# A change to a kernel

A Trainium2 kernel in raw Bass. Each change is traced through the code before it is run; then its result is given, and at the end why.

## The inputs

From the reference program:

~~~python
kernel_name = 'mk_metaformer_d2_conv_nhwc256_r4_8f92ba'
~~~

The reference program's inputs, by name, type and shape:

~~~text
x: float32 [4, 16, 16, 64]
L0_conv_Wq: float32 [64, 64]
L0_conv_Wk: float32 [64, 64]
L0_conv_Wv: float32 [64, 64]
L0_conv_w_lr: float32 [64]
L0_conv_w_forget: float32 [64]
L0_conv_w_eta: float32 [64]
L0_conv_w1_0: float32 [64, 128]
L0_conv_w2_0: float32 [128, 64]
L0_conv_w1_1: float32 [64, 128]
L0_conv_w2_1: float32 [128, 64]
L0_ffn_Wr: float32 [64, 8]
L0_ffn_br: float32 [8]
L0_ffn_ln_g: float32 [8, 64]
L0_ffn_ln_b: float32 [8, 64]
L0_ffn_W1: float32 [8, 64, 256]
L0_ffn_b1: float32 [8, 256]
L0_ffn_W2: float32 [8, 256, 64]
L0_ffn_b2: float32 [8, 64]
L1_conv_w1: float32 [1, 1, 64, 16]
L1_conv_b1: float32 [1, 1, 1, 16]
L1_conv_w2: float32 [3, 3, 64, 16]
L1_conv_b2: float32 [1, 1, 1, 16]
L1_conv_w3: float32 [1, 1, 64, 1]
L1_conv_b3: float32 [1, 1, 1, 1]
L1_ffn_U_i: float32 [64, 64]
L1_ffn_V_i: float32 [64, 64]
L1_ffn_b_i: float32 [64]
L1_ffn_U_f: float32 [64, 64]
L1_ffn_V_f: float32 [64, 64]
L1_ffn_b_f: float32 [64]
L1_ffn_U_c: float32 [64, 64]
L1_ffn_V_c: float32 [64, 64]
L1_ffn_b_c: float32 [64]
L1_ffn_U_o: float32 [64, 64]
L1_ffn_V_o: float32 [64, 64]
L1_ffn_b_o: float32 [64]
~~~

## The kernel

This version passes the check below. Parts that the changes do not touch are left out, as marked.

~~~python
from contextlib import ExitStack
import concourse.bass as bass
from concourse import mybir
import numpy as np
F32 = mybir.dt.float32
ALU = mybir.AluOpType
ACT = mybir.ActivationFunctionType
AX = mybir.AxisListType.X
B, T, C, D = 4, 16, 16, 64
DE = 128
NTOK = B * T * C
NT = NTOK // 128
E, H, HC = 8, 256, 2
W = 16
S = W * W
PADW = W + 2
KAPPA = 0.044715
RT2PI = float(np.sqrt(2.0 / np.pi))
LSTM_UN = 32
FILL, FILL_N = 4, 512
AFTER = (10, 10, 10, 4, 0)
BUSY = (12, 1, 2, 1, 2, 2, 6, 2, 3, 1, 0, 0)
MEM_UN = 4
TP = T + MEM_UN
def wide(ap, n):
    return bass.AP(ap.tensor, ap.offset, [*ap.ap, [0, n]])
def mid(ap, n):
    return bass.AP(ap.tensor, ap.offset, [ap.ap[0], [0, n], *ap.ap[1:]])
def build(nc, i_, out):
    with ExitStack() as ctx:
        def sb(name, shape):
            return ctx.enter_context(nc.sbuf_tensor(name, shape, F32))
        names = {}
        def sem(name):
            if name not in names:
                names[name] = ctx.enter_context(nc.semaphore(name))
            return names[name]
        bk = ctx.enter_context(nc.psum_tensor("bk", [128, 8, 512], F32))
        ident = sb("ident", [128, 128])
        wqkv = sb("wqkv", [128, 3 * D])
        wgate = sb("wgate", [128, 3])
# ... lines 42 to 48 left out
        w1 = sb("w1", [D + 1, E, H])
        w1g = sb("w1g", [128, E, H])
        w2 = sb("w2", [128, E, HC, D])
        b2 = sb("b2", [E, D])
        c1p = sb("c1p", [D + 1, 4, D + 1])
        c1last = sb("c1last", [D + 1, D + 1])
# ... lines 55 to 61 left out
        xs = sb("xs", [128, NT, D])
# ... lines 63 to 79 left out
        KK = sb("KK", [128, NT, 2 * D])
        QV = sb("QV", [128, NT, 2 * D])
# ... lines 82 to 89 left out
        def part(base, n, k):
            return mem[:, base:base + n * k].rearrange("p (n k) -> p n k", n=n)
        WB = B * 2 * DE
        P = part(0, B, 2 * DE)
        M = part(WB, B, 2 * DE)
        Me = part(2 * WB, B, 2 * DE)
        Pf = part(3 * WB, B, 2 * DE)
        Q = part(4 * WB, B, 2 * DE)
# ... lines 98 to 118 left out
        FW = sb("FW", [128, 2 * DE])
        g0F = KK[:, :, :].rearrange("p n c -> p (n c)")
        g1F = QV[:, :, :].rearrange("p n c -> p (n c)")
        h1F = qksq[:, :, :].rearrange("p n c -> p (n c)")
        XT = KK
        x2A = sb("x2A", [128, NTOK])
        t1T = sb("t1T", [128, NTOK])
        L = sb("L", [128, NT, E])
        L2 = sb("L2", [128, NT, E])
        eq = sb("eq", [128, NT, E])
        cum = sb("cum", [128, NT, E])
        pick1 = sb("pick1", [128, NT, E])
        pick2 = sb("pick2", [128, NT, E])
        m1 = sb("m1", [128, NT])
        m2 = sb("m2", [128, NT])
        md = sb("md", [128, NT])
        p1 = sb("p1", [128, NT])
        p2 = sb("p2", [128, NT])
        W8 = sb("W8", [128, NT, E])
        W8T = sb("W8T", [E, NTOK])
        hT = sb("hT", [128, E, HC, NTOK // 2])
        yw = [sb(f"yw{n}", [128, E, D]) for n in range(2)]
        ysum = sb("ysum", [128, NT, D])
        c1a = sb("c1a", [D + 1, D + 1])
        c1b = sb("c1b", [D + 1, D + 1])
        xcT = x2A[0:D + 1]
        img = [sb(f"img{n}", [128, PADW, PADW]) for n in range(2)]
        zim = [sb(f"zim{n}", [128, PADW, PADW]) for n in range(2)]
        rz = [sb(f"rz{n}", [128, S]) for n in range(2)]
        sc0 = sb("sc0", [128, NT, D + 1])
        b3n = sb("b3n", [128, 1])
        A3 = part(3 * WB - NT * D, NT, D)
        scanned = part(3 * WB, NT, D + 1)
        prod = part(4 * WB, NT, D + 1)
        t3T = part(0, S + 2 * LSTM_UN, B)[0:D + 1]
        hring = sb("hring", [D + 1, LSTM_UN, B])
        hist = part((S + 2 * LSTM_UN) * B, S + LSTM_UN, B)[0:D]
        lvh = sb("lvh", [D + 1, 3, D])
        gp = sb("gp", [D, B, 3])
        og = sb("og", [D, B])
        cs = [sb(f"cs{n}", [D, B, 3]) for n in range(2)]
        warm = sb("warm", [1, 2])
        idle = ctx.enter_context(nc.sbuf_tensor("idle", [128, 128 + FILL_N], mybir.dt.bfloat16))
        def inner(t):
            return t[:, 1:1 + W, 1:1 + W]
        block = ctx.enter_context(nc.Block())
        @block.sync
        def _(sp):
            sp.dma_start(xs[:, :, :], i_["x"]).then_inc(sem("ld_x"), 16)
            for dst, key, s in ((ident[:, :], "ident", "ld_id"), (wqkv[:, :], "wqkv", "ld_a"), (wgate[:, :], "wgate", "ld_a"),
                                (gaff[:, :], "gaff", "ld_g"), (gsel[:, :, :], "gsel", "ld_g"), (memw[:, :], "memw", "ld_m"),
                                (lng[:, :], "lng", "ld_w1"), (lnb[:, :], "lnb", "ld_w1"), (w1[:, :, :], "w1", "ld_w1"),
                                (w2[:, :, :, :], "w2", "ld_w2"), (b2[:, :], "b2", "ld_w2"),
                                (wr[D:128, :], "wr", "ld_r"), (br[:, :], "br", "ld_r"), (notfirst[:, :], "notfirst", "ld_r"),
                                (c1p[:, :, :], "c1p", "ld_c1"), (c1last[:, :], "c1last", "ld_c1"),
# ... lines 174 to 177 left out
            sp.wait_ge(sem("x_done"), 1)
            sp.dma_start(out, xs[:, :, :]).then_inc(sem("stored"), 16)
            sp.wait_ge(sem("stored"), 16)
        @block.gpsimd
        def _(pool):
            nc.gpsimd.memset(idle[:, :], 0.0)
            nc.gpsimd.memset(xnT[:, :], 0.0).then_inc(sem("idle"), 1)
            for t in (*kcur, h1T, dT, dh1T):
                nc.gpsimd.memset(t[:, :, :], 0.0)
# ... lines 187 to 193 left out
            for t in (*img, *zim):
                nc.gpsimd.memset(t[:, :, :], 0.0)
            nc.gpsimd.memset(qq[:, :], 0.0)
            nc.gpsimd.memset(warm[:, :], 0.0).then_inc(sem("cleared"), 1)
            def prefetch(t, n):
                nc.gpsimd.tensor_copy(kcur[n][:, :, 0:C], kview(kk, t))
                nc.gpsimd.tensor_copy(vcur[n][:, :, :], kview(vT, t))
                nc.gpsimd.tensor_copy(gcur[n][:, :, :], gates[:, :, :, bass.ds(t, 1)].rearrange("p g b o -> p g (b o)"))
                nc.gpsimd.tensor_copy(lrcur[n][:, :], lrtok[:, bass.ds(t, 1)]).then_inc(sem("pre"), 1)
            def kview(tile, t, lo=0):
                return tile[lo:128, :, bass.ds(t * C, C)]
            pool.wait_ge(sem("cleared"), 1)
            pool.wait_ge(sem("gates"), 5)
            pool.wait_ge(sem("kkT_a"), 2)
            pool.wait_ge(sem("kkT_v"), 2)
            prefetch(0, 0)
            with nc.gpsimd.Fori(0, T, MEM_UN) as i:
                for u in range(MEM_UN):
                    t = i + u
                    n = u % 2
                    pool.wait_ge(sem("pre"), t + 1)
                    pool.wait_ge(sem("m_new"), t + 1)
                    nc.gpsimd.tensor_tensor(Me[:, :, :], M[:, :, :], wide(gcur[n][:, 0, :], 2 * DE), ALU.mult)
                    nc.gpsimd.tensor_tensor(Pf[:, :, :], P[:, :, :], wide(gcur[n][:, 1, :], 2 * DE),
                                            ALU.mult).then_inc(sem("decayed"), 1)
                    pool.wait_ge(sem("decayed"), t + 1)
                    nc.gpsimd.tensor_tensor(Q[:, :, :], Pf[:, :, :], Me[:, :, :], ALU.add).then_inc(sem("Q"), 1)
                    prefetch(t + 1, 1 - n)
            pool.wait_ge(sem("pre"), T + 1)
            nc.gpsimd.memset(h1F[0:D, :], 0.0).then_inc(sem("h1F_zeros"), 1)
            nc.gpsimd.memset(w1g[:, :, :], 0.0)
            nc.gpsimd.memset(x2A[:, :], 0.0).then_inc(sem("zeros"), 1)
            pool.wait_ge(sem("zeros"), 1)
            pool.wait_ge(sem("ld_w1"), 48)
            nc.gpsimd.tensor_tensor(w1g[0:D, :, :], w1[0:D, :, :], wide(lng[:, :], H), ALU.mult).then_inc(sem("w1g"), 1)
            HU = LSTM_UN // 2
            nc.gpsimd.memset(hring[:, :, :], 0.0).then_inc(sem("h_saved"), HU + 1)
            with nc.gpsimd.Fori(0, S, LSTM_UN) as i:
                for u in (0, HU):
                    pool.wait_ge(sem("h_new"), i + (u + HU + 1))
                    nc.gpsimd.tensor_copy(hist[:, bass.ds(i + u, HU), :], hring[0:D, u:u + HU, :]).then_inc(sem("h_saved"), HU)
        @block.tensor
        def _(pe):
            up = ident[64:128, 64:128]
            def busy(count, bank):
                for _ in range(count):
                    nc.tensor.matmul(bk[:, bank, 0:512], idle[:, 0:128], idle[:, 128:128 + 512], start=True, stop=True)
            def keep_busy(place, bank):
                for _ in range(BUSY[place]):
                    nc.tensor.matmul(bk[:, bank, 0:256], idle[:, 0:128], idle[:, 128:128 + 256], start=True, stop=True)
            pe.wait_ge(sem("idle"), 1)
            busy(AFTER[2], 7)
            pe.wait_ge(sem("ld_id"), 16)
            pe.wait_ge(sem("ln"), 1)
            for n in range(NT):
                ins = nc.tensor.transpose(bk[0:D, n // 4, (n % 4) * 128:(n % 4 + 1) * 128], xn[:, n, :], ident[:, :])
                if n % 4 == 3:
                    ins.then_inc(sem("xnT_ps"), 1)
# ... lines 252 to 261 left out
            busy(AFTER[3], 0)
            pe.wait_ge(sem("KK"), 1)
            for n in range(NT):
                ins = nc.tensor.transpose(bk[:, n // 4, (n % 4) * 128:(n % 4 + 1) * 128], KK[:, n, :], ident[:, :])
            ins.then_inc(sem("kkT_ps"), 1)
            pe.wait_ge(sem("QV"), 2)
            for n in range(NT):
                ins = nc.tensor.transpose(bk[:, 4 + n // 4, (n % 4) * 128:(n % 4 + 1) * 128], QV[:, n, :], ident[:, :])
# ... lines 270 to 277 left out
            with nc.tensor.Fori(0, T, MEM_UN) as i:
                for u in range(MEM_UN):
# ... lines 280 to 289 left out
                    nc.tensor.transpose(bk[:, 2, 448:448 + D], kc[0:D, :, :].rearrange("p b c -> p (b c)"),
                                        ident[0:D, 0:D]).then_inc(sem("ktok_ps"), 1)
                    keep_busy(1, 0)
                    pe.wait_ge(sem("g0tok"), t1)
                    nc.tensor.transpose(bk[:, 0, 0:128], g0tok[:, :], ident[:, :]).then_inc(sem("g0T_ps"), 1)
                    for b in range(B):
                        ins = nc.tensor.transpose(bk[:, 3, 256 + b * D:256 + (b + 1) * D], P[D:128, b, 0:DE], up)
# ... lines 297 to 319 left out
                    pe.wait_ge(sem("g1tok"), t1)
                    nc.tensor.transpose(bk[:, 1, 128:256], g1tok[:, :], ident[:, :]).then_inc(sem("g1T_ps"), 1)
                    for b in range(B):
                        ins = nc.tensor.transpose(bk[0:D, 6, b * DE:(b + 1) * DE], P[:, b, DE:DE + D], ident[:, :])
# ... lines 324 to 344 left out
                    def grad21(b):
                        r = slice(32 * b, 32 * b + C)
                        nc.tensor.matmul(bk[:, 4 + b, 192:256], g1tok[r, :], dtok[r, :], start=True, stop=True)
                    grad21(0)
                    pe.wait_ge(sem("da1tok"), t1)
                    nc.tensor.transpose(bk[:, 1, 256:384], da1tok[:, :], ident[:, :]).then_inc(sem("da1T_ps"), 1)
                    grad21(1)
                    grad21(2)
# ... lines 353 to 396 left out
            for n in range(NT):
                if n % 4 == 0:
                    pe.wait_ge(sem("f_g1"), n // 4 + 1)
                nc.tensor.matmul(bk[:, n // 4, (n % 4) * D:(n % 4 + 1) * D], g1F[:, n * 128:(n + 1) * 128], FW[:, DE + D:2 * DE],
                                 start=True, stop=False)
                ins = nc.tensor.matmul(bk[:, n // 4, (n % 4) * D:(n % 4 + 1) * D], h1F[:, n * 128:(n + 1) * 128], ident[:, 64:128],
                                       start=False, stop=True)
                if n % 4 == 3:
                    ins.then_inc(sem("f_y"), 1)
            pe.wait_ge(sem("ld_c1"), 32)
            nc.tensor.matmul(bk[0:D + 1, 2, 0:D + 1], c1p[:, 2, :], c1last[:, :], start=True, stop=True).then_inc(sem("c1_ps"), 1)
# ... lines 408 to 413 left out
            nc.tensor.matmul(bk[0:D + 1, 3, 0:D + 1], c1p[:, 1, :], c1a[:, :], start=True, stop=True).then_inc(sem("c1_ps"), 1)
            pe.wait_ge(sem("c1"), 2)
            nc.tensor.matmul(bk[0:D + 1, 2, 0:D + 1], c1p[:, 0, :], c1b[:, :], start=True, stop=True).then_inc(sem("c1_ps"), 1)
            pe.wait_ge(sem("c1"), 3)
            busy(AFTER[1], 7)
            pe.wait_ge(sem("XT"), 1)
            for n in range(NT):
                ins = nc.tensor.transpose(bk[:, 2 + n // 4, (n % 4) * 128:(n % 4 + 1) * 128], XT[:, n, :], ident[:, :])
                if n % 4 == 3:
                    ins.then_inc(sem("XT_ps"), 1)
            pe.wait_ge(sem("ld_r"), 48)
            pe.wait_ge(sem("t1T"), 2)
            for n in range(NT):
                ins = nc.tensor.matmul(bk[:, 0, n * E:(n + 1) * E], t1T[64:128, n * 128:(n + 1) * 128], wr[64:128, :],
                                       start=True, stop=True)
            ins.then_inc(sem("logit_ps"), 1)
            pe.wait_ge(sem("x2A"), 3)
            pe.wait_ge(sem("ld_w2"), 32)
            def up_proj(hf):
                for e in range(E):
                    for c in range(HC):
                        k = hf * E * HC + e * HC + c
                        if k >= 4:
                            pe.wait_ge(sem("hT"), k - 3)
                        nc.tensor.matmul(bk[:, 4 + k % 4, :], w1g[:, e, c * 128:(c + 1) * 128],
                                         x2A[:, hf * 512:(hf + 1) * 512], start=True, stop=True).then_inc(sem("hid_ps"), 1)
            def down_proj(hf):
                pe.wait_ge(sem("hT"), (hf + 1) * E * HC)
                for j in range(4):
                    n = hf * 4 + j
                    if n >= 2:
                        pe.wait_ge(sem("yw"), n - 1)
                    for e in range(E):
                        for c in range(HC):
                            ins = nc.tensor.matmul(bk[:, 2 + n % 2, e * D:(e + 1) * D], hT[:, e, c, j * 128:(j + 1) * 128],
                                                   w2[:, e, c, :], start=(c == 0), stop=(c == HC - 1))
                    ins.then_inc(sem("y_ps"), 1)
            up_proj(0)
            pe.wait_ge(sem("W8"), 1)
            for n in range(NT):
                ins = nc.tensor.transpose(bk[0:E, n // 4, (n % 4) * 128:(n % 4 + 1) * 128], W8[:, n, :], ident[:, :])
            ins.then_inc(sem("W8T_ps"), 1)
            down_proj(0)
            up_proj(1)
            pe.wait_ge(sem("W8T"), 2)
            for n in range(NT):
                ins = nc.tensor.matmul(bk[:, 0, n * D:(n + 1) * D], W8T[:, n * 128:(n + 1) * 128], b2[:, :],
                                       start=True, stop=True)
            ins.then_inc(sem("yb_ps"), 1)
            down_proj(1)
            pe.wait_ge(sem("ln"), 2)
            for n in range(NT):
                ins = nc.tensor.transpose(bk[0:D, 4 + n // 4, (n % 4) * 128:(n % 4 + 1) * 128], xn[:, n, :], ident[:, :])
                if n % 4 == 3:
                    ins.then_inc(sem("xcT_ps"), 1)
            pe.wait_ge(sem("xcT"), 2)
            for g in range(2):
                for q in range(B):
                    ins = nc.tensor.matmul(bk[32 * q:32 * q + 32, 2 + g, 0:S], c1a[:, 32 * g:32 * g + 32],
                                           xcT[:, q * S:(q + 1) * S], start=True, stop=True)
                ins.then_inc(sem("c1out"), 1)
            def taps(bank, kind, src, first, last):
                for k in range(9):
                    ins = nc.tensor.matmul(bk[:, bank, 0:S], cw[:, kind, k, :], src[:, k // 3:k // 3 + W, k % 3:k % 3 + W],
                                           start=(first and k == 0), stop=(last and k == 8), skip_group_check=True)
                return ins
            pe.wait_ge(sem("ld_cw"), 16)
            pe.wait_ge(sem("img"), 2)
            taps(0, 0, img[0], True, False)
            taps(0, 1, img[1], False, True).then_inc(sem("z_ps"), 1)
            taps(1, 3, img[1], True, False)
            pe.wait_ge(sem("z"), 1)
            taps(0, 2, zim[0], False, True).then_inc(sem("z_ps"), 1)
            pe.wait_ge(sem("z"), 2)
            taps(1, 4, zim[0], False, True).then_inc(sem("z_ps"), 1)
            pe.wait_ge(sem("z"), 3)
            taps(1, 5, zim[1], False, True).then_inc(sem("z_ps"), 1)
            for g in range(2):
                pe.wait_ge(sem("rz"), g + 1)
                for c in range(2):
                    ins = nc.tensor.transpose(bk[:, 2 + g, c * 128:(c + 1) * 128], rz[g][:, c * 128:(c + 1) * 128], ident[:, :])
                ins.then_inc(sem("A3_ps"), 1)
            pe.wait_ge(sem("ln"), 3)
# ... lines 497 to 502 left out
            HU = LSTM_UN // 2
            def inputs_part(par, t):
                for g in range(3):
                    nc.tensor.matmul(bk[0:D, 3 * par + g, 0:HU * B], lu[:, g, :], t3T[:, bass.ds(t, HU), :] if not isinstance(t, int)
                                     else t3T[:, t:t + HU, :], start=True, stop=False, skip_group_check=True)
            inputs_part(0, 0)
            pe.wait_ge(sem("h_saved"), HU + 1)
            with nc.tensor.Fori(0, S, LSTM_UN) as i:
                for u in range(LSTM_UN):
# ... lines 512 to 514 left out
                    for g in range(3):
                        nc.tensor.matmul(bk[0:D, 3 * (u // HU) + g, (u % HU) * B:(u % HU + 1) * B], lvh[:, g, :],
                                         hring[:, (u - 1) % LSTM_UN, :], start=False, stop=True,
                                         skip_group_check=True).then_inc(sem(f"gate{g}_ps"), 1)
                    if u == 1:
                        inputs_part(1, i + HU)
# ... lines 521 to 528 left out
        def _(act):
            def table(f):
                nc.scalar.activation(warm[:, 0:1], warm[:, 1:2], f)
            def root(n):
                act.wait_ge(sem("var"), n)
                nc.scalar.activation(sd[:, :], rs[:, :], ACT.Sqrt).then_inc(sem("std"), 1)
# ... lines 535 to 537 left out
            for n in range(2):
                act.wait_ge(sem("xnT_ps"), n + 1)
                nc.scalar.copy(xnT[0:D, n * 512:(n + 1) * 512], bk[0:D, n, :]).then_inc(sem("xnT"), 1)
            act.wait_ge(sem("qkv_ps"), 4)
            qkv = bk[:, 4:8, 0:384].rearrange("p k (n c) -> p k n c", n=2)
            nc.scalar.activation(qksq[:, :, :].rearrange("p (k n) c -> p k n c", n=2), qkv[:, :, :, 0:2 * D],
                                 ACT.Square).then_inc(sem("qksq"), 1)
            nc.scalar.copy(QV[:, :, D:2 * D].rearrange("p (k n) c -> p k n c", n=2), qkv[:, :, :, 2 * D:3 * D]).then_inc(sem("QV"), 1)
            act.wait_ge(sem("qk_sq"), 1)
            nc.scalar.activation(qkr[:, :, :], qkv2[:, :, :], ACT.Sqrt).then_inc(sem("qk_n"), 1)
# ... lines 548 to 551 left out
            act.wait_ge(sem("kkT_ps"), 1)
            nc.scalar.copy(kk[:, 0:2, 0:S], bk[:, 0, :].rearrange("p (b s) -> p b s", b=2)).then_inc(sem("kkT_a"), 1)
            act.wait_ge(sem("qvT_ps"), 1)
            nc.scalar.copy(vT[:, 0:2, 0:S], bk[:, 4, :].rearrange("p (b s) -> p b s", b=2)).then_inc(sem("kkT_a"), 1)
            nc.scalar.copy(qq[0:D, 0:512], bk[0:D, 4, :]).then_inc(sem("qq"), 1)
            def tokens(t):
                return t.rearrange("p (b c) -> p b c", b=B)[:, :, 0:C]
            with nc.scalar.Fori(0, T, MEM_UN) as i:
                for u in range(MEM_UN):
# ... lines 561 to 567 left out
                    act.wait_ge(sem("g0T_ps"), t1)
                    nc.scalar.copy(g0T[:, :, :], tokens(bk[:, 0, 0:128])).then_inc(sem("g0T"), 1)
                    act.wait_ge(sem("w11T_ps"), t1)
                    nc.scalar.copy(w11T[:, :, :].rearrange("p b e -> p (b e)"), bk[:, 3, 256:512]).then_inc(sem("w11T"), 1)
                    act.wait_ge(sem("a0u"), t1)
                    nc.scalar.activation(a0t[:, :], a0u[:, :], ACT.Tanh, scale=RT2PI * KAPPA).then_inc(sem("a0t"), 1)
# ... lines 574 to 580 left out
                    act.wait_ge(sem("g1T_ps"), t1)
                    nc.scalar.copy(g1T[:, :, :], tokens(bk[:, 1, 128:256])).then_inc(sem("g1T"), 1)
                    act.wait_ge(sem("h1tok_ps"), t1)
                    nc.scalar.activation(h1tok[:, :], bk[:, 0, 128:128 + D], ACT.Copy, scale=lr).then_inc(sem("h1tok"), 1)
# ... lines 585 to 592 left out
                    act.wait_ge(sem("da1T_ps"), t1)
                    nc.scalar.copy(da1T[:, :, :], tokens(bk[:, 1, 256:384])).then_inc(sem("da1T"), 1)
                    act.wait_ge(sem("dh1tok_ps"), t1)
                    nc.scalar.activation(dh1tok[:, :], bk[:, 0, 256:256 + D], ACT.Copy, scale=lr).then_inc(sem("dh1tok"), 1)
# ... lines 597 to 599 left out
            for n in range(2):
                act.wait_ge(sem("f_a1"), n + 1)
                nc.scalar.activation(g1F[:, n * 512:(n + 1) * 512], bk[:, 6 + n, :], ACT.Gelu_apprx_tanh).then_inc(sem("f_g1"), 1)
            table(ACT.Sqrt)
            for k, dst in enumerate((c1a, c1b, c1a)):
                act.wait_ge(sem("c1_ps"), k + 1)
                nc.scalar.copy(dst[:, :], bk[0:D + 1, 2 + k % 2, 0:D + 1]).then_inc(sem("c1"), 1)
                if k == 0:
                    act.wait_ge(sem("w1row_ps"), 1)
                    act.wait_ge(sem("w1g"), 1)
                    nc.scalar.copy(w1g[D:D + 1, :, :].rearrange("p (k n) h -> p k (n h)", k=4), bk[64:65, 4:8, :]).then_inc(sem("w1row"), 1)
            root(2)
            root(3)
            table(ACT.Gelu)
            for n in range(2):
                act.wait_ge(sem("XT_ps"), n + 1)
                nc.scalar.copy(t1T[64:128, n * 512:(n + 1) * 512], bk[64:128, 2 + n, :]).then_inc(sem("t1T"), 1)
                nc.scalar.copy(x2A[0:D, n * 512:(n + 1) * 512], bk[0:D, 2 + n, :]).then_inc(sem("x2A"), 1)
            def gelus(hf):
                if hf == 1:
                    act.wait_ge(sem("y_ps"), 4)
                for k in range(hf * E * HC, (hf + 1) * E * HC):
                    e, c = k % (E * HC) // HC, k % HC
                    act.wait_ge(sem("hid_ps"), k + 1)
                    nc.scalar.activation(hT[:, e, c, :], bk[:, 4 + k % 4, :], ACT.Gelu).then_inc(sem("hT"), 1)
            act.wait_ge(sem("md"), 1)
            nc.scalar.activation(p1[:, :], md[:, :], ACT.Tanh, scale=0.5).then_inc(sem("p12"), 1)
            gelus(0)
            act.wait_ge(sem("W8T_ps"), 1)
            for n in range(2):
                nc.scalar.copy(W8T[:, n * 512:(n + 1) * 512], bk[0:E, n, :]).then_inc(sem("W8T"), 1)
            gelus(1)
            table(ACT.Sqrt)
            root(4)
            for n in range(2):
                act.wait_ge(sem("xcT_ps"), n + 1)
                nc.scalar.copy(xcT[0:D, n * 512:(n + 1) * 512], bk[0:D, 4 + n, :]).then_inc(sem("xcT"), 1)
            for g in range(2):
                act.wait_ge(sem("c1out"), g + 1)
                nc.scalar.activation(inner(img[g]), bk[:, 2 + g, 0:S].rearrange("p (y x) -> p y x", x=W), ACT.Relu).then_inc(sem("img"), 1)
            act.wait_ge(sem("ld_3"), 48)
            act.wait_ge(sem("z"), 2)
            nc.scalar.activation(rz[0][:, :], bk[:, 0, 0:S], ACT.Relu, bias=cb2[:, 0:1]).then_inc(sem("rz"), 1)
            act.wait_ge(sem("z_ps"), 4)
            nc.scalar.activation(rz[1][:, :], bk[:, 1, 0:S], ACT.Relu, bias=cb2[:, 0:1]).then_inc(sem("rz"), 1)
            root(5)
            table(ACT.Tanh)
            act.wait_ge(sem("rec_init"), 1)
            HU = LSTM_UN // 2
            with nc.scalar.Fori(0, S, LSTM_UN) as i:
                for u in range(LSTM_UN):
                    t1 = i + (u + 1)
                    cols = slice((u % HU) * B, (u % HU + 1) * B)
                    bank = 3 * (u // HU)
                    act.wait_ge(sem("gate0_ps"), t1)
                    nc.scalar.activation(gp[:, :, 0:2], wide(bk[0:D, bank, cols], 2), ACT.Tanh)
                    act.wait_ge(sem("gate1_ps"), t1)
                    nc.scalar.activation(bk[0:D, 6, 1:3 * B:3], bk[0:D, bank + 1, cols], ACT.Tanh, scale=0.5).then_inc(sem("in_gate"), 1)
                    act.wait_ge(sem("gate2_ps"), t1)
                    nc.scalar.activation(og[:, :], bk[0:D, bank + 2, cols], ACT.Tanh, scale=0.5)
                    act.wait_ge(sem("c_new"), t1)
                    nc.scalar.activation(bk[0:D, 6, 16:16 + B], cs[u % 2][:, :, 2], ACT.Tanh, scale=0.5).then_inc(sem("tanh_c"), 1)
        @block.vector
        def _(dve):
            links, norms = [0], [0]
            def link(ins):
                links[0] += 1
                ins.then_inc(sem("dve"), 1)
                dve.wait_ge(sem("dve"), links[0])
            def newton(y, v, tmp):
                link(nc.vector.tensor_tensor(tmp, y, y, ALU.mult))
                link(nc.vector.scalar_tensor_tensor(tmp, tmp, -0.5, v, ALU.mult, ALU.mult))
                link(nc.vector.scalar_tensor_tensor(y, tmp, 1.5, y, ALU.add, ALU.mult))
            def rstd():
                norms[0] += 1
                dve.wait_ge(sem("std"), norms[0])
                link(nc.vector.reciprocal(sd[:, :], sd[:, :]))
                newton(sd[:, :], rs[:, :], nt[:, 0:NT])
            def norm(src, dst, eps, signal):
                for n in range(NT):
                    ins = nc.vector.bn_stats(bst[:, n, :], src[:, n, :])
                link(ins)
                for n in range(NT):
                    ins = nc.vector.bn_aggr(mv[:, n, :], bst[:, n, :])
                link(ins)
                nc.vector.tensor_scalar(rs[:, :], mv[:, :, 1], eps, None, ALU.add).then_inc(sem("var"), 1)
                nc.vector.tensor_tensor(xc[:, :, :], src, wide(mv[:, :, 0], D), ALU.subtract)
                rstd()
                ins = nc.vector.tensor_tensor(dst, xc[:, :, :], wide(sd[:, :], D), ALU.mult)
                if signal:
                    ins.then_inc(sem(signal), 1)
                return ins
            dve.wait_ge(sem("ld_x"), 16)
            norm(xs[:, :, :], xn[:, :, :], 1e-6, "ln")
            dve.wait_ge(sem("ld_m"), 16)
            nc.vector.tensor_copy(P[:, :, :], mid(memw[:, :], B)).then_inc(sem("p1_new"), 1)
            dve.wait_ge(sem("qksq"), 1)
            link(nc.vector.tensor_reduce(qkr[:, :, :], qksq[:, :, :].rearrange("p n (a c) -> p n a c", a=2), AX, ALU.add))
# ... lines 698 to 702 left out
            def unit(dst, a):
                return nc.vector.tensor_tensor(dst.rearrange("p (k n) c -> p k n c", n=2), qkv[:, :, :, a * D:(a + 1) * D],
                                               wide(qkr[:, :, a].rearrange("p (k n) -> p k n", n=2), D), ALU.mult)
            unit(KK[:, :, 0:D], 1)
            unit(KK[:, :, D:2 * D], 1).then_inc(sem("KK"), 1)
            unit(QV[:, :, 0:D], 0).then_inc(sem("QV"), 1)
            dve.wait_ge(sem("ld_g"), 32)
            dve.wait_ge(sem("gS"), 2)
# ... lines 711 to 729 left out
            with nc.vector.Fori(0, T, MEM_UN) as i:
                for u in range(MEM_UN):
# ... lines 732 to 739 left out
                    dve.wait_ge(sem("h1T"), t1)
                    nc.vector.tensor_tensor(hv[64:128, :, :], h1T[64:128, :, 0:C], vc[64:128, :, :], ALU.subtract).then_inc(sem("hv"), 1)
                    dve.wait_ge(sem("a0tq"), t1)
                    nc.vector.scalar_tensor_tensor(a0y[:, :], a0s[:, :], -1.0, a0y[:, :], ALU.add, ALU.mult).then_inc(sem("a0z"), 1)
# ... lines 744 to 770 left out
            dve.wait_ge(sem("zeros"), 1)
            nc.vector.memset(x2A[D:D + 1, :], 1.0).then_inc(sem("x2A"), 1)
            dve.wait_ge(sem("m_new"), T + 1)
            link(nc.vector.tensor_tensor(FW2[:, :, :], P[:, 0:2, :], P[:, 2:4, :], ALU.add))
# ... lines 775 to 782 left out
            for n in range(2):
                dve.wait_ge(sem("f_y"), n + 1)
                ins = nc.vector.tensor_tensor(xs[:, 4 * n:4 * n + 4, :], xs[:, 4 * n:4 * n + 4, :],
                                              bk[:, n, 0:4 * D].rearrange("p (n d) -> p n d", n=4), ALU.add)
                link(ins)
            link(norm(xs[:, :, :], XT[:, :, D:2 * D], 1e-5, None))
            link(nc.vector.tensor_tensor(st[:, :], sd[:, :], sd[:, :], ALU.mult))
            link(nc.vector.tensor_tensor(rs[:, :], mv[:, :, 1], st[:, :], ALU.mult))
            nc.vector.tensor_scalar(rs[:, :], rs[:, :], 1e-5, None, ALU.add).then_inc(sem("var"), 1)
            rstd()
            nc.vector.tensor_tensor(XT[:, :, 0:D], XT[:, :, D:2 * D], wide(sd[:, :], D), ALU.mult).then_inc(sem("XT"), 1)
            dve.wait_ge(sem("logit_ps"), 1)
            link(nc.vector.tensor_tensor(L[:, :, :], bk[:, 0, 0:NT * E].rearrange("p (n e) -> p n e", n=NT), mid(br[:, :], NT), ALU.add))
            def first_max(src, m, pick):
                link(nc.vector.tensor_reduce(m[:, :], src[:, :, :], AX, ALU.max))
                link(nc.vector.tensor_tensor(eq[:, :, :], src[:, :, :], wide(m[:, :], E), ALU.is_equal))
                flat = "p n e -> p (n e)"
                link(nc.vector.tensor_tensor_scan(cum[:, :, :].rearrange(flat), notfirst[:, :], eq[:, :, :].rearrange(flat),
                                                  0.0, ALU.mult, ALU.add))
                link(nc.vector.scalar_tensor_tensor(pick[:, :, :], cum[:, :, :], 1.0, eq[:, :, :], ALU.is_equal, ALU.mult))
            first_max(L, m1, pick1)
            link(nc.vector.scalar_tensor_tensor(L2[:, :, :], pick1[:, :, :], -3.0e38, L[:, :, :], ALU.mult, ALU.add))
            first_max(L2, m2, pick2)
            nc.vector.tensor_tensor(md[:, :], m1[:, :], m2[:, :], ALU.subtract).then_inc(sem("md"), 1)
            dve.wait_ge(sem("p12"), 1)
            nc.vector.tensor_scalar(p2[:, :], p1[:, :], -0.5, 0.5, ALU.mult, ALU.add)
            link(nc.vector.tensor_scalar(p1[:, :], p1[:, :], 0.5, 0.5, ALU.mult, ALU.add))
            link(nc.vector.tensor_tensor(pick1[:, :, :], pick1[:, :, :], wide(p1[:, :], E), ALU.mult))
            link(nc.vector.tensor_tensor(pick2[:, :, :], pick2[:, :, :], wide(p2[:, :], E), ALU.mult))
            nc.vector.tensor_tensor(W8[:, :, :], pick1[:, :, :], pick2[:, :, :], ALU.add).then_inc(sem("W8"), 1)
            def combine(hf):
                for j in range(4):
                    n = hf * 4 + j
                    if n == NT - 1:
                        dve.wait_ge(sem("ysum"), n)
                        nc.vector.tensor_tensor(xs[:, 0:n, :], xs[:, 0:n, :], ysum[:, 0:n, :], ALU.add)
                    dve.wait_ge(sem("y_ps"), n + 1)
                    nc.vector.tensor_tensor(yw[n % 2][:, :, :], bk[:, 2 + n % 2, :].rearrange("p (e d) -> p e d", e=E),
                                            wide(W8[:, n, :], D), ALU.mult).then_inc(sem("yw"), 1)
                    dve.wait_ge(sem("yw"), n + 1)
                    nc.vector.tensor_reduce(ysum[:, n, :], yw[n % 2][:, :, :].rearrange("p e d -> p d e"), AX, ALU.add).then_inc(sem("ysum"), 1)
            nc.vector.memset(t3T[D:D + 1, :, :], 1.0).then_inc(sem("t3T"), 1)
            dve.wait_ge(sem("ld_l"), 32)
            nc.vector.memset(lvh[D:D + 1, :, :], 0.0)
            nc.vector.tensor_scalar(lvh[0:D, :, :], lv[:, :, :], 0.5, None, ALU.mult)
            dve.wait_ge(sem("ld_3"), 48)
            nc.vector.tensor_scalar(b3n[:, :], b3[:, :], -1.0, None, ALU.mult)
            dve.wait_ge(sem("W8"), 1)
            combine(0)
            dve.wait_ge(sem("yb_ps"), 1)
            link(nc.vector.tensor_tensor(xs[:, :, :], xs[:, :, :], bk[:, 0, :].rearrange("p (n d) -> p n d", n=NT), ALU.add))
            combine(1)
            dve.wait_ge(sem("ysum"), NT)
            link(nc.vector.tensor_tensor(xs[:, NT - 1, :], xs[:, NT - 1, :], ysum[:, NT - 1, :], ALU.add))
            norm(xs[:, :, :], xn[:, :, :], 1e-6, "ln")
            dve.wait_ge(sem("ln"), 2)
            nc.vector.tensor_tensor(xs[:, :, :], xs[:, :, :], xn[:, :, :], ALU.add)
            for k, (need, bank) in enumerate(((1, 0), (2, 0), (3, 1))):
                dve.wait_ge(sem("z_ps"), need)
                nc.vector.tensor_scalar(inner(zim[bank]), bk[:, bank, 0:S].rearrange("p (y x) -> p y x", x=W), cb2[:, 0:1], None,
                                        ALU.add).then_inc(sem("z"), 1)
            for g in range(2):
                dve.wait_ge(sem("A3_ps"), g + 1)
                for c in range(2):
                    ins = nc.vector.tensor_copy(A3[:, c::2, 32 * g:32 * g + 32],
                                                bk[:, 2 + g, c * 128:(c + 1) * 128].rearrange("p (q o) -> p q o", q=B))
                link(ins)
            link(nc.vector.tensor_tensor(prod[:, :, 1:D + 1], A3[:, :, :], mid(w3[:, :], NT), ALU.mult))
            link(nc.vector.tensor_reduce(st[:, :], prod[:, :, 1:D + 1], AX, ALU.add))
            link(nc.vector.tensor_scalar(prod[:, :, 0:1], wide(st[:, :], 1), -1.0, b3n[:, 0:1], ALU.mult, ALU.add))
            link(nc.vector.tensor_tensor_scan(scanned[:, :, :].rearrange("p n d -> p (n d)"), sc0[:, :, :].rearrange("p n d -> p (n d)"),
                                              prod[:, :, :].rearrange("p n d -> p (n d)"), 0.0, ALU.mult, ALU.subtract))
            link(nc.vector.tensor_tensor(xs[:, :, :], xs[:, :, :], scanned[:, :, 0:D], ALU.add))
            norm(xs[:, :, :], xn[:, :, :], 1e-5, "ln")
            for n in range(2):
                dve.wait_ge(sem("t3T_ps"), n + 1)
# ... lines 859 to 866 left out
            HU = LSTM_UN // 2
# ... lines 868 to 886 left out
def layouts(a):
# ... lines 888 to 916 left out
    w2 = np.asarray(a["L1_conv_w2"]).reshape(9, D, 16).transpose(1, 0, 2)
# ... lines 918 to 931 left out
    o["cb2"] = np.tile(np.asarray(a["L1_conv_b2"]).reshape(16), 8)[:, None]
# ... lines 933 to 937 left out
def kernel(**inputs):
# ... lines 939 to 942 left out
    for name, v in layouts(inputs).items():
        arrays[f"in_{name}"] = v
        aps[name] = nc.dram_tensor(f"in_{name}", v.shape, mybir.dt.from_np(v.dtype), kind="ExternalInput").ap()
    out = nc.dram_tensor("out", (128, NT, D), F32, kind="ExternalOutput").ap()
# ... lines 947 to 951 left out
~~~

## The check

Each version is built for the chip and then run in the instruction-level simulator with its race detector on. The run must end, and the outputs must be finite and agree with the reference within bounds. A version can fail by a data race, a semaphore race, a deadlock, NaN or inf, wrong values, a read of memory that it has not written, or a refusal by the build. The simulator fills memory that was never written with NaN and refuses most reads of bytes that still belong to an earlier tile. The race detector takes semaphore waits and drains, with what follows from them, as order. Queue order serves between TensorE's matmuls and transposes, except in the row-tile case below; on another engine it does not order a compute instruction's write after an earlier compute instruction's read, whatever the distance. It also counts as data races, when nothing orders them, two engines on one PSUM bank and 32-partition quadrant, reads included; two matmuls from different row tiles of one tiling mode into one bank and quadrant; and two Pool instructions in which different Q7 cores both read or both write the same 16 partitions, the cores being counted from each operand's start partition. A wait on an engine's compute instruction covers its earlier compute instructions. Most reads of SBUF or PSUM bytes last written under another tensor's name are refused, padding included.

## Change 1, to the kernel above

~~~diff
--- before.py
+++ after.py
@@ -18,8 +18,8 @@
 RT2PI = float(np.sqrt(2.0 / np.pi))
 LSTM_UN = 32
 FILL, FILL_N = 4, 512
-AFTER = (10, 10, 10, 4, 0)
-BUSY = (12, 1, 2, 1, 2, 2, 6, 2, 3, 1, 0, 0)
+AFTER = (10, 14, 10, 4, 0)
+BUSY = (12, 1, 4, 1, 2, 2, 7, 2, 3, 1, 1, 0)
 MEM_UN = 4
 TP = T + MEM_UN
 def wide(ap, n):
@@ -137,8 +137,13 @@
         W8 = sb("W8", [128, NT, E])
         W8T = sb("W8T", [E, NTOK])
         hT = sb("hT", [128, E, HC, NTOK // 2])
-        yw = [sb(f"yw{n}", [128, E, D]) for n in range(2)]
-        ysum = sb("ysum", [128, NT, D])
+        yT = [sb(f"yT{n}", [128, NTOK // 2]) for n in range(2)]
+        fold = sb("fold", [128, D])
+        pick3 = sb("pick3", [128, E])
+        halves = QV[:, :, :].rearrange("p n c -> p (n c)")
+        W3 = halves[:, 0:NTOK // 2].bitcast(mybir.dt.bfloat16)
+        sel = halves[:, NTOK // 2:NTOK].bitcast(mybir.dt.bfloat16)
+        rest = KK[:, :, :].rearrange("p n c -> p (n c)")
         c1a = sb("c1a", [D + 1, D + 1])
         c1b = sb("c1b", [D + 1, D + 1])
         xcT = x2A[0:D + 1]
@@ -226,6 +231,9 @@
             pool.wait_ge(sem("zeros"), 1)
             pool.wait_ge(sem("ld_w1"), 48)
             nc.gpsimd.tensor_tensor(w1g[0:D, :, :], w1[0:D, :, :], wide(lng[:, :], H), ALU.mult).then_inc(sem("w1g"), 1)
+            pool.wait_ge(sem("f_y"), 2)
+            pool.wait_ge(sem("w1g"), 1)
+            nc.gpsimd.memset(W3, 0.0).then_inc(sem("zeros3"), 1)
             HU = LSTM_UN // 2
             nc.gpsimd.memset(hring[:, :, :], 0.0).then_inc(sem("h_saved"), HU + 1)
             with nc.gpsimd.Fori(0, S, LSTM_UN) as i:
@@ -429,38 +437,55 @@
             ins.then_inc(sem("logit_ps"), 1)
             pe.wait_ge(sem("x2A"), 3)
             pe.wait_ge(sem("ld_w2"), 32)
-            def up_proj(hf):
-                for e in range(E):
-                    for c in range(HC):
-                        k = hf * E * HC + e * HC + c
-                        if k >= 4:
-                            pe.wait_ge(sem("hT"), k - 3)
-                        nc.tensor.matmul(bk[:, 4 + k % 4, :], w1g[:, e, c * 128:(c + 1) * 128],
-                                         x2A[:, hf * 512:(hf + 1) * 512], start=True, stop=True).then_inc(sem("hid_ps"), 1)
-            def down_proj(hf):
-                pe.wait_ge(sem("hT"), (hf + 1) * E * HC)
+            def up_proj(g):
+                for c in range(HC):
+                    k = g * HC + c
+                    if k >= 4:
+                        pe.wait_ge(sem("hT"), k - 3)
+                    nc.tensor.matmul(bk[:, 4 + k % 4, :], w1g[:, g % E, c * 128:(c + 1) * 128],
+                                     x2A[:, g // E * 512:(g // E + 1) * 512], start=True, stop=True).then_inc(sem("hid_ps"), 1)
+            def spread(g):
+                if g >= 2:
+                    pe.wait_ge(sem("hw"), g - 1)
+                nc.tensor.matmul(bk[:, g % 2, :], sel[:, g % E * 128:(g % E + 1) * 128], W3[:, g // E * 512:(g // E + 1) * 512],
+                                 start=True, stop=True).then_inc(sem("spread"), 1)
+            def down_proj(g):
+                hf, e = g // E, g % E
+                if e == 0:
+                    nc.tensor.matmul(bk[0:D, 2 + hf, :], b2[:, :], W8T[:, hf * 512:(hf + 1) * 512], start=True, stop=False,
+                                     skip_group_check=True)
+                pe.wait_ge(sem("hw"), g + 1)
+                for c in range(HC):
+                    ins = nc.tensor.matmul(bk[c * D:(c + 1) * D, 2 + hf, :], w2[:, e, c, :], hT[:, e, c, :],
+                                           start=(e == 0 and c == 1), stop=(e == E - 1), skip_group_check=True)
+                ins.then_inc(sem("down"), 1)
+            def back(hf):
+                pe.wait_ge(sem("yT"), hf + 1)
                 for j in range(4):
-                    n = hf * 4 + j
-                    if n >= 2:
-                        pe.wait_ge(sem("yw"), n - 1)
-                    for e in range(E):
-                        for c in range(HC):
-                            ins = nc.tensor.matmul(bk[:, 2 + n % 2, e * D:(e + 1) * D], hT[:, e, c, j * 128:(j + 1) * 128],
-                                                   w2[:, e, c, :], start=(c == 0), stop=(c == HC - 1))
-                    ins.then_inc(sem("y_ps"), 1)
-            up_proj(0)
+                    ins = nc.tensor.matmul(bk[:, 2 + hf, j * D:(j + 1) * D], yT[hf][:, j * 128:(j + 1) * 128], fold[:, :],
+                                           start=True, stop=True)
+                ins.then_inc(sem("back"), 1)
+            for g in range(3):
+                up_proj(g)
             pe.wait_ge(sem("W8"), 1)
             for n in range(NT):
                 ins = nc.tensor.transpose(bk[0:E, n // 4, (n % 4) * 128:(n % 4 + 1) * 128], W8[:, n, :], ident[:, :])
             ins.then_inc(sem("W8T_ps"), 1)
-            down_proj(0)
-            up_proj(1)
+            for g in range(3, 5):
+                up_proj(g)
+            pe.wait_ge(sem("sel"), 1)
+            pe.wait_ge(sem("W3"), 2)
             pe.wait_ge(sem("W8T"), 2)
-            for n in range(NT):
-                ins = nc.tensor.matmul(bk[:, 0, n * D:(n + 1) * D], W8T[:, n * 128:(n + 1) * 128], b2[:, :],
-                                       start=True, stop=True)
-            ins.then_inc(sem("yb_ps"), 1)
-            down_proj(1)
+            for g in range(2 * E):
+                spread(g)
+                if g + 5 < 2 * E:
+                    up_proj(g + 5)
+                if g >= 1:
+                    down_proj(g - 1)
+                if g == E + 2:
+                    back(0)
+            down_proj(2 * E - 1)
+            back(1)
             pe.wait_ge(sem("ln"), 2)
             for n in range(NT):
                 ins = nc.tensor.transpose(bk[0:D, 4 + n // 4, (n % 4) * 128:(n % 4 + 1) * 128], xn[:, n, :], ident[:, :])
@@ -615,20 +640,25 @@
                 act.wait_ge(sem("XT_ps"), n + 1)
                 nc.scalar.copy(t1T[64:128, n * 512:(n + 1) * 512], bk[64:128, 2 + n, :]).then_inc(sem("t1T"), 1)
                 nc.scalar.copy(x2A[0:D, n * 512:(n + 1) * 512], bk[0:D, 2 + n, :]).then_inc(sem("x2A"), 1)
-            def gelus(hf):
-                if hf == 1:
-                    act.wait_ge(sem("y_ps"), 4)
-                for k in range(hf * E * HC, (hf + 1) * E * HC):
-                    e, c = k % (E * HC) // HC, k % HC
-                    act.wait_ge(sem("hid_ps"), k + 1)
-                    nc.scalar.activation(hT[:, e, c, :], bk[:, 4 + k % 4, :], ACT.Gelu).then_inc(sem("hT"), 1)
+            def gelus(g):
+                if g >= E:
+                    act.wait_ge(sem("down"), g - E + 1)
+                for c in range(HC):
+                    act.wait_ge(sem("hid_ps"), g * HC + c + 1)
+                    nc.scalar.activation(hT[:, g % E, c, :], bk[:, 4 + (g * HC + c) % 4, :], ACT.Gelu).then_inc(sem("hT"), 1)
             act.wait_ge(sem("md"), 1)
             nc.scalar.activation(p1[:, :], md[:, :], ACT.Tanh, scale=0.5).then_inc(sem("p12"), 1)
-            gelus(0)
+            for g in range(3):
+                gelus(g)
             act.wait_ge(sem("W8T_ps"), 1)
+            act.wait_ge(sem("W3"), 2)
             for n in range(2):
                 nc.scalar.copy(W8T[:, n * 512:(n + 1) * 512], bk[0:E, n, :]).then_inc(sem("W8T"), 1)
-            gelus(1)
+            for g in range(3, 2 * E):
+                gelus(g)
+                if g == E + 3:
+                    act.wait_ge(sem("down"), E)
+                    nc.scalar.copy(yT[0][:, :], bk[:, 2, :]).then_inc(sem("yT"), 1)
             table(ACT.Sqrt)
             root(4)
             for n in range(2):
@@ -810,30 +840,38 @@
             link(nc.vector.tensor_tensor(pick1[:, :, :], pick1[:, :, :], wide(p1[:, :], E), ALU.mult))
             link(nc.vector.tensor_tensor(pick2[:, :, :], pick2[:, :, :], wide(p2[:, :], E), ALU.mult))
             nc.vector.tensor_tensor(W8[:, :, :], pick1[:, :, :], pick2[:, :, :], ALU.add).then_inc(sem("W8"), 1)
-            def combine(hf):
-                for j in range(4):
-                    n = hf * 4 + j
-                    if n == NT - 1:
-                        dve.wait_ge(sem("ysum"), n)
-                        nc.vector.tensor_tensor(xs[:, 0:n, :], xs[:, 0:n, :], ysum[:, 0:n, :], ALU.add)
-                    dve.wait_ge(sem("y_ps"), n + 1)
-                    nc.vector.tensor_tensor(yw[n % 2][:, :, :], bk[:, 2 + n % 2, :].rearrange("p (e d) -> p e d", e=E),
-                                            wide(W8[:, n, :], D), ALU.mult).then_inc(sem("yw"), 1)
-                    dve.wait_ge(sem("yw"), n + 1)
-                    nc.vector.tensor_reduce(ysum[:, n, :], yw[n % 2][:, :, :].rearrange("p e d -> p d e"), AX, ALU.add).then_inc(sem("ysum"), 1)
+            nc.vector.tensor_tensor(fold[:, :], ident[:, 0:D], ident[:, D:2 * D], ALU.add)
+            link(nc.vector.tensor_tensor(pick3[:, :], ident[:, 0:E], ident[:, 32:32 + E], ALU.add))
+            link(nc.vector.tensor_tensor(pick3[:, :], pick3[:, :], ident[:, 64:64 + E], ALU.add))
+            nc.vector.tensor_copy(sel.rearrange("p (e m) -> p e m", e=E), wide(pick3[:, :], 128)).then_inc(sem("sel"), 1)
             nc.vector.memset(t3T[D:D + 1, :, :], 1.0).then_inc(sem("t3T"), 1)
             dve.wait_ge(sem("ld_l"), 32)
             nc.vector.memset(lvh[D:D + 1, :, :], 0.0)
             nc.vector.tensor_scalar(lvh[0:D, :, :], lv[:, :, :], 0.5, None, ALU.mult)
             dve.wait_ge(sem("ld_3"), 48)
             nc.vector.tensor_scalar(b3n[:, :], b3[:, :], -1.0, None, ALU.mult)
-            dve.wait_ge(sem("W8"), 1)
-            combine(0)
-            dve.wait_ge(sem("yb_ps"), 1)
-            link(nc.vector.tensor_tensor(xs[:, :, :], xs[:, :, :], bk[:, 0, :].rearrange("p (n d) -> p n d", n=NT), ALU.add))
-            combine(1)
-            dve.wait_ge(sem("ysum"), NT)
-            link(nc.vector.tensor_tensor(xs[:, NT - 1, :], xs[:, NT - 1, :], ysum[:, NT - 1, :], ALU.add))
+            dve.wait_ge(sem("zeros3"), 1)
+            dve.wait_ge(sem("W8T_ps"), 1)
+            for n in range(2):
+                cols = slice(n * 512, (n + 1) * 512)
+                link(nc.vector.tensor_copy(W3[0:E, cols], bk[0:E, n, :]))
+                link(nc.vector.tensor_tensor(rest[32:32 + E, cols], bk[0:E, n, :], W3[0:E, cols], ALU.subtract))
+                link(nc.vector.tensor_copy(W3[32:32 + E, cols], rest[32:32 + E, cols]))
+                nc.vector.tensor_tensor(W3[64:64 + E, cols], rest[32:32 + E, cols], W3[32:32 + E, cols],
+                                        ALU.subtract).then_inc(sem("W3"), 1)
+            def add_back(hf):
+                dve.wait_ge(sem("back"), hf + 1)
+                link(nc.vector.tensor_tensor(xs[:, 4 * hf:4 * hf + 4, :], xs[:, 4 * hf:4 * hf + 4, :],
+                                             bk[:, 2 + hf, 0:4 * D].rearrange("p (n d) -> p n d", n=4), ALU.add))
+            for g in range(2 * E):
+                dve.wait_ge(sem("hT"), (g + 1) * HC)
+                dve.wait_ge(sem("spread"), g + 1)
+                nc.vector.tensor_tensor(hT[:, g % E, :, :], hT[:, g % E, :, :], mid(bk[:, g % 2, :], HC), ALU.mult).then_inc(sem("hw"), 1)
+                if g == E + 3:
+                    add_back(0)
+            dve.wait_ge(sem("down"), 2 * E)
+            nc.vector.tensor_copy(yT[1][:, :], bk[:, 3, :]).then_inc(sem("yT"), 1)
+            add_back(1)
             norm(xs[:, :, :], xn[:, :, :], 1e-6, "ln")
             dve.wait_ge(sem("ln"), 2)
             nc.vector.tensor_tensor(xs[:, :, :], xs[:, :, :], xn[:, :, :], ALU.add)
~~~

### Trace

1. Hunks, in order.
   - Constants: AFTER[1] 10→14, BUSY[2] 2→4, BUSY[6] 6→7, BUSY[10] 0→1.
   - Tensors: `yw` and `ysum` go. `yT` (2×[128,512] fp32), `fold` and `pick3` come. `W3` and `sel` are bf16 views of QV, and `rest` is a view of KK.
   - Pool: waits f_y≥2 and w1g≥1, clears `W3`, signals zeros3.
   - PE: `up_proj(g)`, `spread` (banks 0/1), `down_proj` (banks 2/3), `back` (banks 2/3).
   - ACT: `gelus(g)`, W8T copies now behind W3≥2, `yT[0]` copy.
   - DVE: `fold`, `pick3`, `sel`, the `W3` split, the `hT` scaling, `yT[1]`, `add_back`.

2. Fillers. `busy(AFTER[1], 7)` stands after c1≥3. ACT's third c1 copy follows its read of banks 4:8 for w1row, so bank 7 has no open reader, and four more matmuls change nothing. The BUSY[6] and BUSY[10] call sites are left out. BUSY[6] already ran with a nonzero count; place 10 is newly active in an unseen bank, so a small doubt stays open.

3. Space and semaphores. Removed: 2×2048 + 2048 = 6144 bytes per partition. Added: 4096 + 256 + 32 = 4384. SBUF use falls. Eight semaphore names come and four go.

4. Aliases. Is QV still live as g1F when `W3` and `sel` are written? PE's last g1F read lies under the second f_y increment. Pool waits f_y≥2, and DVE waited `f_y`, n+1 for both n. The ACT writers precede through f_g1. Each half is 512 floats = 1024 bf16; the halves do not overlap, and the tensor name stays QV. For `rest`, XT (the same KK) is read by PE before W8T_ps, which DVE awaits; DVE's own XT read precedes the XT increment that PE awaited. Both are ordered.

5. Who loads `ident` for DVE? DVE prints no ld_id wait here, but PE waits ld_id≥16 before its transposes, and DVE has waited logit_ps. Ordered through PE. `fold` carries no increment, but sel≥1 on PE covers earlier DVE instructions. The two `pick3` steps are linked before the `sel` copy.

6. The split. W8T transposes fill rows 0:8 of banks 0 and 1. `W3[0:E]` takes the bf16 high part; `rest[32:40]` the remainder, `W3[32:40]` its bf16, `W3[64:72]` the last remainder. In the subtractions the inputs share a start quadrant: PSUM 0 with SBUF 0, then 32 with 32. The Trainium skill's quadrant rule concerns two SBUF inputs, and it is met. Links separate each dependent pair, and zeros3 precedes all of it. `sel[p,e,m]` is 1 at p = e, 32+e, 64+e; all other rows of `W3` were cleared. The K=128 product is therefore hi+mid+lo, close to fp32, repeated on 128 output rows. Nothing unwritten is read.

7. Does ACT's read of banks 0/1 collide with DVE's? ACT waits W3≥2, whose increment ends the n=1 split; all DVE reads are earlier. PE's first `spread` waits W3≥2 and W8T≥2, so both readers are finished. The earlier logits in bank 0 were read by DVE before W8.

8. `spread` reuse: g=2 writes bank 0 after hw≥1 (DVE g=0 done); g=15 writes bank 1 after hw≥14 (g=13 done). Closed.

9. `hT`. g=0: ACT writes slot 0 (hT 1,2), DVE waits hT≥2 and spread≥1, scales in place from one PSUM and one SBUF operand, hw=1; PE waits hw≥1. g=8: ACT rewrites slot 0 after down≥1, after PE's reads, themselves after DVE's scaling. g=15: down≥8 guards slot 7. The shape [128,2,512] matches `mid(bk[:, g % 2, :], HC)`.

10. PSUM accumulation. Bias: K=8, M=64 into `bk[0:D, 2+hf, :]`, start=True. Then c=0 has start=False, so it adds; c=1 with start=True at e=0 writes partitions 64:128. On trn2 the Trainium skill states that a start clears the bits of the bank only on the written quadrants, here 2 and 3, so the bias in 0 and 1 keeps its bits. Is the K=8 matmul a different row tile from K=128? Both operands start at partition 0 and the tiling sizes differ, so it is not two row tiles of one mode. Columns: w2 [128,64] against hT [128,512] gives [64,512]. Correct.

11. `back`: yT^T·fold gives 128 tokens × 64, and fold adds row d to row 64+d, which joins the c halves. It lands at columns j·64; `add_back` reads 0:256 as n=4 into xs slots 4hf..4hf+3. Token order is n·128+p, as before. Bank 2 was read by ACT before yT=1, bank 3 by DVE before yT=2.

12. yT has two incrementing engines. Can DVE's meet the wait for 1? DVE increments after down≥16, which PE reaches only after `back(0)` has passed yT≥1. The ACT increment thus precedes DVE's, and the wait for 2 needs both. No semaphore race.

13. Deadlock, start. up_proj(0..2) needs hT≤2; up_proj(3),(4) reach k=9 and need hT≥6, which gelus(0..2) supply before ACT waits W8T_ps. W8T_ps is issued ahead of up_proj(3). DVE then gives W3, ACT gives W8T, PE goes on. Pool's f_y wait has no dependence on w1row.

14. Middle, PE g=10: spread(10) needs hw≥9; up_proj(15), k=31, needs hT≥28, that is gelus(13). That needs down≥6 and hid_ps≥28, both issued by g=8. Before it ACT copies yT[0] after down≥8, issued at g=8. down_proj(9) needs hw≥10, DVE g=9, not blocked. back(0) needs yT≥1. DVE blocks on back≥1 only after g=11, whose spread(11) follows back(0). In general up_proj(g+5) needs gelus(g+3), needing down≥g−4, while g−1 are already issued. End: down 16, yT=2, back=2. No cycle.

15. Afterwards: transposes into banks 4/5 follow ln≥2, behind hw=16 and hT=32; c1out in banks 2/3 follows add_back through ln; taps in banks 0/1 follow hw. xs updates are linked before `norm`. ACT's xcT overwrite of x2A follows xcT_ps, after all up_proj reads. No remaining reader of `yw`, `ysum` or `y_ps` is printed.

16. No fault emerges. The riskiest new access is DVE's in-place `hT` scaling with slot reuse, closed by `act.wait_ge(sem("down"), g - E + 1)` and `pe.wait_ge(sem("hw"), g + 1)`. The unseen BUSY[10] call is the main residual doubt. Forecast: it passes.

Verdict before the run: it passes the check (chance of passing: 84 in 100).

### Result

The version passed the check.

## Why change 1 passed

A near version deadlocked:

~~~text
DeadlockException: Deadlock detected!
simulate(): machine quiescent with 42 timeline(s) still parked — deadlock:
  core 0 I-1007: parked on SemWait { wait: SyncWait { sync_type: semaphore, id: 194, ant_name: Some("hT"), wait_mode: sem_ge_imm, wait_value: Some(21), wait_reg: None }, receive_overhead_ns: 29 }
  core 0 I-1785: parked on SemWait { wait: SyncWait { sync_type: semaphore, id: 202, ant_name: Some("down"), wait_mode: sem_ge_imm, wait_value: Some(8), wait_reg: None }, receive_overhead_ns: 8 }
[cut]
~~~

From that version to this one:

~~~diff
--- before.py
+++ after.py
@@ -657,5 +657,5 @@
             for g in range(3, 2 * E):
                 gelus(g)
-                if g == E + 1:
+                if g == E + 3:
                     act.wait_ge(sem("down"), E)
                     nc.scalar.copy(yT[0][:, :], bk[:, 2, :]).then_inc(sem("yT"), 1)
~~~

The delicate spot is where ACT, in order, pauses for `yT[0]`: `if g == E + 3:` then `act.wait_ge(sem("down"), E)`. The rule comes from the code. PE must issue `down_proj(7)` to bring `down` to 8. It does so in trip g=8, after `up_proj(13)`, whose k=26 and 27 need `hT` at 23 and 24. With E=8 the pause follows `gelus(11)`, which leaves `hT` at 24, so PE gets through and `down` reaches 8. This is the earliest placement that works: after `gelus(10)` `hT` would be 22, short of 23 (not run).

The near version paused after `gelus(9)`, with `hT` at 20. PE, in trip g=7, stands at `up_proj(12)`, k=24, whose `pe.wait_ge(sem("hT"), k - 3)` asks for 21: I-1007. The odd value excludes DVE, whose `hT` waits are even. I-1785 asks `down` for 8. `gelus(15)` also has that wait, but ACT cannot be there with `hT` below 21, so it is the copy's wait. PE has then signalled `down` only up to 6, and neither can move.

The later copy is still in time. `back(0)`, in trip 10, needs `yT` at 1, and `up_proj(15)`, earlier in that trip, needs `hT` at 28, from `gelus(13)`, which follows the copy.

The trace in hindsight. The forecast was right. Step 14 decided it: its general relation, `up_proj(g+5)` needs `gelus(g+3)`, gives at g=8 exactly `gelus(11)`, after which the copy waits. The step said that `down` at 8 is "issued at g=8" but did not set that trip's need for `hT` at 24 against the copy's place, so the zero margin went unnamed. Step 16 put the greatest risk in the `hT` slot reuse instead.

Step 2 rested on left-out call sites of `keep_busy`. The result settles for the checker that BUSY[10] at 1 does no damage. It also settles there step 10's question about the K=8 bias matmul sharing a bank with K=128 matmuls; it settles neither on a chip.

To carry over. When a software-pipelined loop gets an extra wait on an in-order engine, work out the trip in which the awaited signal is issued and what that trip needs first from the waiting engine, and check that the wait is placed after those outputs.
